# Reordering the per-step work lists of the ScalarE and TensorE blocks in the pipelined round

A Trainium2 kernel in raw Bass, reviewed for correctness before it was run.

## The reference

~~~python
import numpy as np
import jax
import jax.numpy as jnp
def _softmax(x, axis=-1):
    return jax.nn.softmax(x, axis=axis)
def _gelu(x):
    return jax.nn.gelu(x, approximate=True)
def _silu(x):
    return jax.nn.silu(x)
def _sigmoid(x):
    return jax.nn.sigmoid(x)
def _layernorm(x, axis=-1, eps=1e-05):
    m = jnp.mean(x, axis=axis, keepdims=True)
    v = jnp.var(x, axis=axis, keepdims=True)
    return (x - m) / jnp.sqrt(v + eps)
def _scatter_add(tgt, idx, src, axis=0):
    return tgt.at[idx].add(src)
def _segment_sum(src, seg, n):
    return jax.ops.segment_sum(src, seg, n)
kernel_name = 'mk_prb_d2_jaxref_r8_318fe0'
def setup_inputs(seed: int=0):
    np.random.seed(seed)
    _w = jnp.asarray
    def _L0_attn_setup():
        import jax, jax.numpy as jnp
        import numpy as np
        HEADS = 4
        DIM_HEAD = 32
        EPS = 1e-05
        key = jax.random.key(seed)
        ks = jax.random.split(key, 6)
        b, n, dim = (8, 512, 128)
        hidden = HEADS * DIM_HEAD
        x = jax.random.normal(ks[0], (b, n, dim), dtype=jnp.float32)
        gamma = jnp.ones((1, 1, dim), dtype=jnp.float32)
        beta = jnp.zeros((1, 1, dim), dtype=jnp.float32)
        w_qkv = jax.random.normal(ks[1], (dim, hidden * 3), dtype=jnp.float32) / np.sqrt(dim)
        w_out = jax.random.normal(ks[2], (hidden, dim), dtype=jnp.float32) / np.sqrt(hidden)
        b_out = jnp.zeros((dim,), dtype=jnp.float32)
        return {'x': x, 'gamma': gamma, 'beta': beta, 'w_qkv': w_qkv, 'w_out': w_out, 'b_out': b_out}
    _L0_attn_in = _L0_attn_setup()
    def _L0_ffn_setup():
        import jax, jax.numpy as jnp
        import numpy as np
        DIM = 128
        HIDDEN = 256
        N_EXPERTS = 8
        TOP_K = 2
        EPS = 1e-06
        def rms_norm(x, scale, eps=EPS):
            ms = jnp.mean(jnp.square(x.astype(jnp.float32)), axis=-1, keepdims=True)
            s = scale.astype(jnp.float32) * jax.lax.rsqrt(ms + eps)
            return x * s.astype(x.dtype)
        def moe_linear(xf, ids, W):
            E = W.shape[0]
            out = jnp.zeros((xf.shape[0], W.shape[1]), dtype=xf.dtype)
            for e in range(E):
                out = out + jnp.where((ids == e)[:, None], xf @ W[e].T, 0.0)
            return out
        key = jax.random.key(seed)
        k1, k2, k3, k4 = jax.random.split(key, 4)
        x = jax.random.normal(k1, (4, 512, DIM), dtype=jnp.float32)
        norm_scale = jnp.ones((DIM,), dtype=jnp.float32)
        w_router = jax.random.normal(k2, (N_EXPERTS, DIM), dtype=jnp.float32) / np.sqrt(DIM)
        lim_up = np.sqrt(6.0 / (DIM + 2 * HIDDEN))
        w_up = jax.random.uniform(k3, (N_EXPERTS, 2 * HIDDEN, DIM), dtype=jnp.float32, minval=-lim_up, maxval=lim_up)
        lim_dn = np.sqrt(6.0 / (HIDDEN + DIM))
        w_down = jax.random.uniform(k4, (N_EXPERTS, DIM, HIDDEN), dtype=jnp.float32, minval=-lim_dn, maxval=lim_dn)
        return {'x': x, 'norm_scale': norm_scale, 'w_router': w_router, 'w_up': w_up, 'w_down': w_down}
    _L0_ffn_in = _L0_ffn_setup()
    def _L1_attn_setup():
        import math
        import jax, jax.numpy as jnp
        import numpy as np
        HEADS = 16
        DIM_HEAD = 64
        NUM_NULL_KV = 2
        ATTN_SCALE = 8.0
        LN_EPS = 1e-05
        def _alibi_slopes(heads):
            start = 2.0 ** (-2.0 ** (-(math.log2(heads) - 3.0)))
            return np.array([start * start ** i for i in range(heads)], dtype=np.float32)
        def _l2norm(t):
            return t / jnp.maximum(jnp.linalg.norm(t, axis=-1, keepdims=True), 1e-12)
        key = jax.random.key(seed)
        ks = jax.random.split(key, 5)
        b, n, dim = (4, 256, 128)
        return {'x': jax.random.normal(ks[0], (b, n, dim), dtype=jnp.float32), 'gamma': jnp.ones((dim,), dtype=jnp.float32), 'w_q': jax.random.normal(ks[1], (dim, HEADS * DIM_HEAD), dtype=jnp.float32) * 0.02, 'w_kv': jax.random.normal(ks[2], (dim, 2 * HEADS * DIM_HEAD), dtype=jnp.float32) * 0.02, 'null_kv': jax.random.normal(ks[3], (HEADS, 2 * NUM_NULL_KV, DIM_HEAD), dtype=jnp.float32), 'q_scale': jnp.ones((DIM_HEAD,), dtype=jnp.float32), 'k_scale': jnp.ones((DIM_HEAD,), dtype=jnp.float32), 'w_out': jax.random.normal(ks[4], (HEADS * DIM_HEAD, dim), dtype=jnp.float32) * 0.02}
    _L1_attn_in = _L1_attn_setup()
    def _L1_ffn_setup():
        import jax, jax.numpy as jnp
        import numpy as np
        N_EXPERTS = 8
        N_GROUP = 4
        TOPK_GROUP = 2
        TOP_K = 2
        HIDDEN = 128
        INTER = 256
        B, S = (1, 128)
        def _grouped_topk(scores):
            T, E = scores.shape
            per_group = E // N_GROUP
            group_scores = scores.reshape(T, N_GROUP, per_group).max(-1)
            _, gidx = jax.lax.top_k(group_scores, TOPK_GROUP)
            gmask = jnp.zeros((T, N_GROUP), scores.dtype).at[jnp.arange(T)[:, None], gidx].set(1.0)
            smask = jnp.repeat(gmask, per_group, axis=1)
            masked = jnp.where(smask > 0, scores, 0.0)
            topk_w, topk_ids = jax.lax.top_k(masked, TOP_K)
            topk_w = topk_w / topk_w.sum(-1, keepdims=True)
            return (topk_ids, topk_w)
        key = jax.random.key(seed)
        k1, k2, k3, k4 = jax.random.split(key, 4)
        return {'hidden_states': jax.random.normal(k1, (B, S, HIDDEN), jnp.float32), 'gate_w': jax.random.normal(k2, (N_EXPERTS, HIDDEN), jnp.float32) * 0.02, 'w13_weight': jax.random.normal(k3, (N_EXPERTS, 2 * INTER, HIDDEN), jnp.float32) * 0.02, 'w2_weight': jax.random.normal(k4, (N_EXPERTS, HIDDEN, INTER), jnp.float32) * 0.02}
    _L1_ffn_in = _L1_ffn_setup()
    _d = {'L0_attn_x': _L0_attn_in['x'], 'L0_attn_gamma': _L0_attn_in['gamma'], 'L0_attn_beta': _L0_attn_in['beta'], 'L0_attn_w_qkv': _L0_attn_in['w_qkv'], 'L0_attn_w_out': _L0_attn_in['w_out'], 'L0_attn_b_out': _L0_attn_in['b_out'], 'L0_ffn_norm_scale': _L0_ffn_in['norm_scale'], 'L0_ffn_w_router': _L0_ffn_in['w_router'], 'L0_ffn_w_up': _L0_ffn_in['w_up'], 'L0_ffn_w_down': _L0_ffn_in['w_down'], 'L1_attn_gamma': _L1_attn_in['gamma'], 'L1_attn_w_q': _L1_attn_in['w_q'], 'L1_attn_w_kv': _L1_attn_in['w_kv'], 'L1_attn_null_kv': _L1_attn_in['null_kv'], 'L1_attn_q_scale': _L1_attn_in['q_scale'], 'L1_attn_k_scale': _L1_attn_in['k_scale'], 'L1_attn_w_out': _L1_attn_in['w_out'], 'L1_ffn_gate_w': _L1_ffn_in['gate_w'], 'L1_ffn_w13_weight': _L1_ffn_in['w13_weight'], 'L1_ffn_w2_weight': _L1_ffn_in['w2_weight']}
    _x0 = _d['L0_attn_x']
    _d['L0_attn_x'] = jax.random.normal(jax.random.fold_in(jax.random.key(seed), 1), (8, 256, 128), dtype=_x0.dtype)
    del _x0
    return _d
def reference(L0_attn_x, L0_attn_gamma, L0_attn_beta, L0_attn_w_qkv, L0_attn_w_out, L0_attn_b_out, L0_ffn_norm_scale, L0_ffn_w_router, L0_ffn_w_up, L0_ffn_w_down, L1_attn_gamma, L1_attn_w_q, L1_attn_w_kv, L1_attn_null_kv, L1_attn_q_scale, L1_attn_k_scale, L1_attn_w_out, L1_ffn_gate_w, L1_ffn_w13_weight, L1_ffn_w2_weight):
    def _L0_attn_ref(x, gamma, beta, w_qkv, w_out, b_out):
        import jax, jax.numpy as jnp
        import numpy as np
        HEADS = 4
        DIM_HEAD = 32
        EPS = 1e-05
        b, n, dim = x.shape
        mean = jnp.mean(x, axis=2, keepdims=True)
        var = jnp.var(x, axis=2, keepdims=True)
        xn = (x - mean) / jnp.sqrt(var + EPS) * gamma + beta
        qkv = jnp.einsum('bnc,ck->bnk', xn, w_qkv)
        q, k, v = jnp.split(qkv, 3, axis=2)
        def to_heads(t):
            return t.reshape(b, n, HEADS, DIM_HEAD)
        q, k, v = (to_heads(q), to_heads(k), to_heads(v))
        q = q * DIM_HEAD ** (-0.5)
        k = jax.nn.softmax(k, axis=1)
        context = jnp.einsum('bnhd,bnhe->bhde', k, v)
        out = jnp.einsum('bhde,bnhd->bnhe', context, q)
        out = out.reshape(b, n, HEADS * DIM_HEAD)
        out = jnp.einsum('bnk,kc->bnc', out, w_out) + b_out
        return out + x
    def _L0_ffn_ref(x, norm_scale, w_router, w_up, w_down):
        import jax, jax.numpy as jnp
        import numpy as np
        DIM = 128
        HIDDEN = 256
        N_EXPERTS = 8
        TOP_K = 2
        EPS = 1e-06
        def rms_norm(x, scale, eps=EPS):
            ms = jnp.mean(jnp.square(x.astype(jnp.float32)), axis=-1, keepdims=True)
            s = scale.astype(jnp.float32) * jax.lax.rsqrt(ms + eps)
            return x * s.astype(x.dtype)
        def moe_linear(xf, ids, W):
            E = W.shape[0]
            out = jnp.zeros((xf.shape[0], W.shape[1]), dtype=xf.dtype)
            for e in range(E):
                out = out + jnp.where((ids == e)[:, None], xf @ W[e].T, 0.0)
            return out
        B, S, D = x.shape
        skip = x
        xn = rms_norm(x, norm_scale)
        scores = (xn @ w_router.T).astype(jnp.float32)
        scores_topk, idx = jax.lax.top_k(scores, TOP_K)
        weights = jax.nn.softmax(scores_topk, axis=-1)
        xf = jnp.broadcast_to(xn[..., None, :], (B, S, TOP_K, D)).reshape(-1, D)
        ids = idx.reshape(-1)
        up = moe_linear(xf, ids, w_up)
        u, gate = jnp.split(up, 2, axis=-1)
        h = u * jax.nn.silu(gate)
        down = moe_linear(h, ids, w_down)
        down = down.reshape(B, S, TOP_K, D)
        out = jnp.sum(down * weights[..., None].astype(down.dtype), axis=-2)
        return out + skip
    def _L1_attn_ref(x, gamma, w_q, w_kv, null_kv, q_scale, k_scale, w_out):
        import math
        import jax, jax.numpy as jnp
        import numpy as np
        HEADS = 16
        DIM_HEAD = 64
        NUM_NULL_KV = 2
        ATTN_SCALE = 8.0
        LN_EPS = 1e-05
        def _alibi_slopes(heads):
            start = 2.0 ** (-2.0 ** (-(math.log2(heads) - 3.0)))
            return np.array([start * start ** i for i in range(heads)], dtype=np.float32)
        def _l2norm(t):
            return t / jnp.maximum(jnp.linalg.norm(t, axis=-1, keepdims=True), 1e-12)
        b, n, dim = x.shape
        mu = jnp.mean(x, axis=-1, keepdims=True)
        var = jnp.mean(jnp.square(x - mu), axis=-1, keepdims=True)
        xn = (x - mu) * jax.lax.rsqrt(var + LN_EPS) * gamma
        q = (xn @ w_q).reshape(b, n, HEADS, DIM_HEAD).transpose(0, 2, 1, 3)
        kv = xn @ w_kv
        k, v = jnp.split(kv, 2, axis=-1)
        k = k.reshape(b, n, HEADS, DIM_HEAD).transpose(0, 2, 1, 3)
        v = v.reshape(b, n, HEADS, DIM_HEAD).transpose(0, 2, 1, 3)
        nkv = null_kv.reshape(HEADS, NUM_NULL_KV, 2, DIM_HEAD)
        nk = jnp.broadcast_to(nkv[:, :, 0][None], (b, HEADS, NUM_NULL_KV, DIM_HEAD))
        nv = jnp.broadcast_to(nkv[:, :, 1][None], (b, HEADS, NUM_NULL_KV, DIM_HEAD))
        k = jnp.concatenate([nk, k], axis=2)
        v = jnp.concatenate([nv, v], axis=2)
        q = _l2norm(q) * q_scale
        k = _l2norm(k) * k_scale
        sim = jnp.einsum('bhid,bhjd->bhij', q, k) * ATTN_SCALE
        j = n + NUM_NULL_KV
        rows = jnp.arange(n)
        cols = jnp.arange(j)
        dist = -jnp.abs(cols[None, :] - (rows[:, None] + NUM_NULL_KV)).astype(sim.dtype)
        slopes = jnp.asarray(_alibi_slopes(HEADS))
        sim = sim + dist[None, None] * slopes[None, :, None, None]
        causal_mask = cols[None, :] > rows[:, None] + NUM_NULL_KV
        neg = -jnp.finfo(sim.dtype).max
        sim = jnp.where(causal_mask[None, None], neg, sim)
        attn = jax.nn.softmax(sim, axis=-1)
        out = jnp.einsum('bhij,bhjd->bhid', attn, v)
        out = out.transpose(0, 2, 1, 3).reshape(b, n, HEADS * DIM_HEAD)
        return out @ w_out
    def _L1_ffn_ref(hidden_states, gate_w, w13_weight, w2_weight):
        import jax, jax.numpy as jnp
        import numpy as np
        N_EXPERTS = 8
        N_GROUP = 4
        TOPK_GROUP = 2
        TOP_K = 2
        HIDDEN = 128
        INTER = 256
        B, S = (1, 128)
        def _grouped_topk(scores):
            T, E = scores.shape
            per_group = E // N_GROUP
            group_scores = scores.reshape(T, N_GROUP, per_group).max(-1)
            _, gidx = jax.lax.top_k(group_scores, TOPK_GROUP)
            gmask = jnp.zeros((T, N_GROUP), scores.dtype).at[jnp.arange(T)[:, None], gidx].set(1.0)
            smask = jnp.repeat(gmask, per_group, axis=1)
            masked = jnp.where(smask > 0, scores, 0.0)
            topk_w, topk_ids = jax.lax.top_k(masked, TOP_K)
            topk_w = topk_w / topk_w.sum(-1, keepdims=True)
            return (topk_ids, topk_w)
        Bm, Sm, H = hidden_states.shape
        x = hidden_states.reshape(-1, H)
        T = x.shape[0]
        scores = jax.nn.softmax(x @ gate_w.T, axis=-1)
        topk_ids, topk_w = _grouped_topk(scores)
        combine = jnp.zeros((T, N_EXPERTS), x.dtype).at[jnp.arange(T)[:, None], topk_ids].add(topk_w)
        gu = jnp.einsum('th,eih->tei', x, w13_weight)
        gate, up = (gu[..., :INTER], gu[..., INTER:])
        act = jax.nn.silu(gate) * up
        act = act * combine[:, :, None]
        out = jnp.einsum('tei,ehi->th', act, w2_weight)
        return out.reshape(Bm, Sm, H)
    x = L0_attn_x
    xn = _layernorm(x, axis=-1)
    x = x + _L0_attn_ref(xn, L0_attn_gamma, L0_attn_beta, L0_attn_w_qkv, L0_attn_w_out, L0_attn_b_out) + _L0_ffn_ref(xn, L0_ffn_norm_scale, L0_ffn_w_router, L0_ffn_w_up, L0_ffn_w_down)
    xn = _layernorm(x, axis=-1)
    x = x + _L1_attn_ref(xn, L1_attn_gamma, L1_attn_w_q, L1_attn_w_kv, L1_attn_null_kv, L1_attn_q_scale, L1_attn_k_scale, L1_attn_w_out) + _L1_ffn_ref(xn, L1_ffn_gate_w, L1_ffn_w13_weight, L1_ffn_w2_weight)
    return x
_drawn_inputs = setup_inputs
def setup_inputs(seed=0):
    import zlib
    import numpy as np
    out = dict(_drawn_inputs(seed))
    spreads = {'L0_attn_gamma': (1.0, 0.6),
     'L0_attn_beta': (0.0, 0.1),
     'L0_attn_b_out': (0.0, 0.1),
     'L0_ffn_norm_scale': (1.0, 0.567),
     'L1_attn_gamma': (1.0, 0.6),
     'L1_attn_q_scale': (1.0, 0.6),
     'L1_attn_k_scale': (1.0, 0.6)}
    factors = {'L1_attn_w_q': 3.581,
     'L1_attn_w_kv': 2.904,
     'L1_attn_null_kv': 3.992,
     'L1_ffn_gate_w': 8.0,
     'L1_ffn_w13_weight': 8.0,
     'L1_ffn_w2_weight': 8.0}
    for name, (base, spread) in spreads.items():
        noise = np.random.default_rng([zlib.crc32(name.encode()), seed]).standard_normal(out[name].shape)
        drawn = base * np.exp(spread * noise) if base else spread * noise
        out[name] = jnp.asarray(drawn.astype(out[name].dtype))
    for name, factor in factors.items():
        out[name] = (out[name] * factor).astype(out[name].dtype)
    return out
~~~

## The kernel before

This version passed the check below.

Parts that the change does not touch are left out, as marked.

~~~python
from contextlib import ExitStack
import numpy as np
import concourse.bass as bass
from concourse import mybir
F32 = mybir.dt.float32
F32R = mybir.dt.float32r
U32 = mybir.dt.uint32
ALU = mybir.AluOpType
ACT = mybir.ActivationFunctionType
AX = mybir.AxisListType
P = 128
B, S, D = 8, 256, 128
T = S // P
E = 8
HID = 256
HB = HID // P
H0, DH0 = 4, 32
H1, DH1 = 16, 64
HD1 = H1 * DH1
HP = H1 // 2
NULL = 2
KEYS = NULL + S
SIM_SCALE = 8.0
GROUPS = 4
LN_EPS, RMS_EPS = 1e-5, 1e-6
HALF = 8
STEPS = T * HP
ROUND = STEPS + 6
PIECES = 2 * ROUND
NULL_PARTS = (0, 32, 64)
NULL_ROWS = 96
FAR = 1e38
# ... lines 33 to 59 left out
def build(nc, x, w_small, w_up0, w_dn0, w_qkv1, w_out1, w_up1, w_dn1, null_k, null_v, consts, distance, out):
    ctx = ExitStack()
    with ctx:
        def sb(name, shape, dt=F32):
            return ctx.enter_context(nc.sbuf_tensor(name, shape, dt))
        def bank(name):
            return ctx.enter_context(nc.psum_tensor(name, [P, 512], F32))
        def sem(name):
            return ctx.enter_context(nc.semaphore(name))
# ... lines 69 to 177 left out
        QKT = [f"qkT{n}" for n in range(8)]
        PROJ = [f"proj{n}" for n in range(8)]
        TURNS = QKT[:4] + [x for n in range(4) for x in (f"qkT{n + 4}", f"v{n}")]
        SS = lambda n: [f"ss{n}", f"floor{n}"]
        LN = lambda r: [f"stats{r}", f"aggr{r}"]
        TOP = lambda r: [f"{n}{r}" for n in ("max", "idx", "idxf")]
# ... lines 184 to 229 left out
        def in_round(b, steps, m0=True, m1=True, f0=True, f1=True, h=True):
            for p in range(ROUND):
                for step in steps:
                    step(b, p, m0, m1, f0, f1, h)
        def heads(step):
            return lambda b, p, m0, m1, f0, f1, h: step(b, p, m0, m1) if h else None
        def experts(step):
            return lambda b, p, m0, m1, f0, f1, h: step(b, p, m0, m1)
        def fronts(front0, front1):
# ... lines 239 to 245 left out
            return piece(0), piece(1)
        def all_rounds(engine, *steps):
            in_round(-1, steps, m1=False, h=False)
            with engine.Fori(0, B - 2) as b:
# ... lines 250 to 285 left out
        def _(pool):
# ... lines 287 to 323 left out
            def front1(b, k):
# ... lines 325 to 351 left out
                if k == PIECES - 1:
                    pool.wait_ge(*act_f1.at(b, "xfh1"))
                    pool.wait_ge(*pe_moe[1].at(b - 1, f"u{E - 1}"))
                    nc.gpsimd.tensor_tensor(xf_l[1][:], xfT[:], xf_h[1][:].bitcast(F32), ALU.subtract)\
                        .then_inc(*pool_f1("xfl1"))
            def scores(b, p, m0, m1):
                if 1 <= p <= STEPS:
                    p1 = p - 1
# ... lines 360 to 381 left out
            nc.gpsimd.tensor_tensor(up_l[1][:].rearrange("p e n -> p (e n)"), raw_up[1],
                                    up_h[1][:].rearrange("p e n -> p (e n)").bitcast(F32), ALU.subtract)\
                .then_inc(up_lo[1], 1)
            front = fronts(front0, front1)
            all_rounds(pool, heads(scores), front[0], front[1])
        @block.scalar
        def _(act):
# ... lines 389 to 404 left out
                    nc.scalar.activation(keT, b_front[:, S:2 * S], ACT.Exp, bias=nkmax[:], accum_out=ksum[:, 0:1])\
                        .then_inc(*act_f0("kexp"))
                if k == 14:
                    act.wait_ge(*pe_f0.at(b, "vk0"))
                    nc.scalar.activation(vk[:].rearrange("p a t d -> p (a t d)"), b_front[:], ACT.Copy).then_inc(*act_f0("vk"))
                if k == 16:
                    act.wait_ge(*pe_f0.at(b, "mix"))
                    nc.scalar.activation(mix[:], b_front[:, 0:D], ACT.Copy).then_inc(*act_f0("mix"))
                if k == 36:
                    act.wait_ge(*dve_f0.at(b, "gap"))
                    nc.scalar.activation(tw[0][:, 1], tw[0][:, 0], ACT.Exp).then_inc(*act_f0("topexp"))
                if k == 17:
                    act.wait_ge(*pe_moe[0].at(b - 1, f"u{E - 1}"))
                    act.wait_ge(*act_f0.at(b, "xfT"))
                    nc.scalar.activation(xf_h[0][:], xfT[:], ACT.Copy).then_inc(*act_f0("xfh"))
            def front1(b, k):
                if k == 24:
                    act.wait_ge(*pe_f0.at(b + 1, "out0"))
                    act.wait_ge(*pool_f0.at(b + 1, "xfl"))
                    act.wait_ge(*pe_f1.at(b, "T1"))
                    nc.scalar.activation(xaT[:], b_front[:, 0:S], ACT.Copy, scale=gamma1).then_inc(*act_f1("xaT1"))
                    nc.scalar.activation(xfT[:], b_front[:, S:2 * S], ACT.Copy).then_inc(*act_f1("xfT1"))
                if k == 25:
                    act.wait_ge(*dve_f1.at(b, "nrmax"))
                    for t in range(T):
                        nc.scalar.activation(prob[:, t], rt[1][:, t], ACT.Exp, bias=tw[1][:, 0, t:t + 1],
                                             accum_out=tw[1][:, 1, t:t + 1]).then_inc(*act_f1(f"rexp{t}"))
                if k == 19 and isinstance(b, int) and b == 0:
                    biases(range(6, H1))
                    act.wait_ge(nv_in, 48)
                    act.wait_ge(nv_zero, 1)
                    for row in NULL_PARTS:
                        rows = slice(row, row + NULL * HALF)
                        nc.scalar.activation(nvbd[rows], raw_nv[rows], ACT.Copy).then_inc(nv_high, 1)
                if 26 <= k < 34:
                    n = k - 26
                    act.wait_ge(*pe_f1.at(b, f"proj{n}"))
                    if n == 0:
                        act.wait_ge(up_lo[1], 1)
                        act.wait_ge(*pe_f1.at(b - 1, "qkT7"))
                    part = qk[:, n // 4, n // 2 % 2, n % 2 * 512:n % 2 * 512 + 512]
                    nc.scalar.activation(part, proj_bank(b, n)[:], ACT.Copy).then_inc(*act_f1(f"proj{n}"))
                    act.wait_ge(*act_f1.at(b, f"proj{n}"))
                    act.wait_ge(*(dve_f1.at(b, f"ss{n - 1}") if n else dve_f1.at(b - 1, "ss7")))
                    nc.scalar.activation(sq[:], part, ACT.Square).then_inc(*act_f1(f"sq{n}"))
                if 34 <= k < 42:
                    n = k - 34
                    w, t, g = n // 4, n // 2 % 2, n % 2
                    act.wait_ge(*pe_f1.at(b, f"qkT{n}"))
                    if n == 0:
                        act.wait_ge(qscale_set, 2)
                        act.wait_ge(up_lo[0], 4)
                        act.wait_ge(*pe_heads.at(b - 1, f"simB{STEPS - 1}"))
                    dst = kT[:, 4 * g:4 * g + 4, NULL + t * P:NULL + (t + 1) * P] if w else qT[:, 4 * g:4 * g + 4, t * P:(t + 1) * P]
                    nc.scalar.activation(dst,
                                         turn_bank(f"qkT{n}")[:].rearrange("p (h q) -> p h q", h=4), ACT.Copy,
                                         **({} if w else {"scale": qscale[:]})).then_inc(*act_f1(f"qkT{n}"))
                if 38 <= k < 42:
                    n = k - 38
                    act.wait_ge(*pe_f1.at(b, f"v{n}"))
                    if n == 0:
                        act.wait_ge(nv_set, 1)
                        act.wait_ge(*pe_heads.at(b - 1, f"pv{STEPS - 1}"))
                    nc.scalar.activation(v[:, n // 2, n % 2 * 512:n % 2 * 512 + 512], turn_bank(f"v{n}")[:], ACT.Copy)\
                        .then_inc(*act_f1(f"v{n}"))
                if k == PIECES - 1:
                    act.wait_ge(*act_f1.at(b, "xfT1"))
                    act.wait_ge(*pe_moe[1].at(b - 1, f"u{E - 1}"))
                    nc.scalar.activation(xf_h[1][:], xfT[:], ACT.Copy).then_inc(*act_f1("xfh1"))
            def tanh(b, p, m0, m1):
                for half in halves_at(p, 7) if m1 else []:
                    act.wait_ge(*(pe_heads.at(b, f"op{half - 1}") if half else pe_heads.at(b - 1, f"op{STEPS // 4 - 1}")))
                    act.wait_ge(*pe_heads.at(b, f"pvn{half}"))
                    nc.scalar.activation(oT[:].rearrange("p a q -> p (a q)"), b_pv[:], ACT.Copy)\
                        .then_inc(*act_heads(f"oT{half}"))
                for layer, e in experts_at(p, m0, m1):
                    act.wait_ge(*pe_moe[layer].at(b + 1 - layer, f"g{e}"))
                    if e < 2:
                        l1, b1, e1 = expert_before(b + 1 - layer, layer, 0)
                        act.wait_ge(*dve_moe[l1].at(b1, f"hid{E - 2 + e}"))
                    else:
                        act.wait_ge(*dve_moe[layer].at(b + 1 - layer, f"hid{e - 2}"))
                    nc.scalar.activation(th[e % 2][:], b_gate[:], ACT.Tanh, scale=0.5).then_inc(*act_moe[layer](f"th{e}"))
            def scores(b, p, m0, m1):
                qt = p // HP
                n = NULL + P * (qt + 1)
                if p < STEPS:
                    for i, ab in enumerate("AB"):
                        h = 2 * (p % HP) + i
                        act.wait_ge(*dve_heads.at(b, f"sim{ab}{p}"))
                        nc.scalar.activation(prb[p % 2][:, i, 0:n], prb[p % 2][:, i, 0:n], ACT.Exp, scale=-1.0,
                                             bias=mneg[:, qt, h:h + 1], accum_out=lsum[:, qt, h:h + 1])\
                            .then_inc(*act_heads(f"exp{ab}{p}"))
            def values(b, p, m0, m1):
                if 1 <= p <= STEPS:
                    p1 = p - 1
                    n1 = P * (p1 // HP + 1)
                    act.wait_ge(*pe_heads.at(b, f"prT{p1}"))
                    if p1 >= 3:
                        act.wait_ge(*pe_heads.at(b, f"pv{p1 - 3}"))
                    nc.scalar.activation(prT[p1 % 3][:, :, 0:n1], b_prT[:, 0:2 * n1].rearrange("p (a n) -> p a n", a=2),
                                         ACT.Copy).then_inc(*act_heads(f"prT{p1}"))
            def split_up0(parts):
                act.wait_ge(up0_in, 16)
                for c in parts:
                    nc.scalar.activation(quarter(up_h[0], c), quarter(raw_up[0], c), ACT.Copy).then_inc(up_hi[0], 1)
            def biases(heads):
                act.wait_ge(dist_in, 16)
                for h in heads:
                    nc.scalar.activation(bias[:, h], dist, ACT.Copy, scale=slopes()[h]).then_inc(bias_set, 1)
            for k in range(12):
                front0(0, k)
            split_up0((0, 1))
            front0(0, 12)
            split_up0((2, 3))
            for k in range(13, 15):
                front0(0, k)
            biases(range(0, 6))
            for k in range(15, 18):
                front0(0, k)
            act.wait_ge(up1_in, 16)
            nc.scalar.activation(up_h[1][:].rearrange("p e n -> p (e n)"), raw_up[1], ACT.Copy).then_inc(up_hi[1], 1)
            for k in range(18, PIECES):
                front0(0, k)
            front = fronts(front0, front1)
            all_rounds(act, experts(tanh), heads(scores), front[0], heads(values), front[1])
        @block.vector
        def _(dve):
            for prog in (dve_f0, dve_f1, *dve_moe, dve_heads):
                dve.sem_inc(prog.sem, 2 * prog.per)
            nc.vector.memset(gpad[:], -1.0).then_inc(pad_set, 1)
            def layer_norm_stats(b, f, r, src):
                for t in range(T):
                    ins = nc.vector.bn_stats(stats[r][:, t], src[:, t])
                ins.then_inc(*f(f"stats{r}"))
                dve.wait_ge(*f.at(b, f"stats{r}"))
                dve.sem_inc(dve_met, 1)
                for t in range(T):
                    ins = nc.vector.bn_aggr(mv[r][:, t], stats[r][:, t])
                ins.then_inc(*f(f"aggr{r}"))
            def normalise(dst, src, r):
                for t in range(T):
                    ins = nc.vector.tensor_scalar(dst[:, t], src[:, t], mv[r][:, t, 0:1], rstd[r][:, t:t + 1],
                                                  ALU.subtract, ALU.mult)
                return ins
            def top2_max(b, f, i, src):
                for t in range(T):
                    ins = nc.vector.max(top[i][:, t], src[:, t])
                ins.then_inc(*f(f"max{i}"))
                dve.wait_ge(*f.at(b, f"max{i}"))
                dve.sem_inc(dve_met, 1)
                for t in range(T):
                    ins = nc.vector.max_index(topi[i][:, t], top[i][:, t], src[:, t])
                ins.then_inc(*f(f"idx{i}"))
            def top2_float(b, f, i):
                dve.wait_ge(*f.at(b, f"idx{i}"))
                nc.vector.tensor_copy(topf[i][:], topi[i][:, :, 0:2]).then_inc(*f(f"idxf{i}"))
            def weigh(b, f, i, w):
                for k in range(2):
                    for t in range(T):
                        ins = nc.vector.tensor_scalar(one[i][:, k, t], iota8, topf[i][:, t, k:k + 1], w(k, t),
                                                      ALU.is_equal, ALU.mult)
                ins.then_inc(*f(f"one{i}"))
            def combine(b, f, i):
                dve.wait_ge(*dve_moe[i].at(b - 1, f"y{E - 1}"))
                dve.wait_ge(*f.at(b, f"one{i}"))
                nc.vector.tensor_tensor(cw[i][:], one[i][:, 0], one[i][:, 1], ALU.add).then_inc(*f(f"cw{i}"))
            def front0(b, k):
                if k == 0:
                    dve.wait_ge(x_loaded, b * 16 + 32)
                    layer_norm_stats(b, dve_f0, 0, x_in)
                if k == 2:
                    dve.wait_ge(*pool_f0.at(b, "rstd0"))
                    normalise(xn, x_in, 0).then_inc(*dve_f0("xn0"))
                if k == 4:
                    dve.wait_ge(*dve_f0.at(b, "xn0"))
                    layer_norm_stats(b, dve_f0, 1, xn)
                if k == 6:
                    dve.wait_ge(*pool_f0.at(b, "rstds"))
                    dve.wait_ge(*pe_f1.at(b - 2, "T1"))
                    normalise(tin, xn, 1)
                if k == 7:
                    for t in range(T):
                        ins = nc.vector.tensor_scalar(tin[:, T + t], xn[:, t], rstd[1][:, T + t:T + t + 1], None, ALU.mult)
                    ins.then_inc(*dve_f0("tin0"))
                if k == 11:
                    dve.wait_ge(*pe_f0.at(b, "qk0"))
                    nc.vector.tensor_reduce(nkmax[:], b_front[:, S:2 * S], AX.X, ALU.max, negate=True)\
                        .then_inc(*dve_f0("nkmax"))
                if k == 13:
                    dve.wait_ge(*act_f0.at(b, "kexp"))
                    nc.vector.reciprocal(ksum[:, 1:2], ksum[:, 0:1]).then_inc(*dve_f0("rksum"))
                    dve.wait_ge(*dve_f0.at(b, "rksum"))
                    nc.vector.tensor_scalar(qsT[:], b_front[:, 0:S], ksum[:, 1:2], float(DH0) ** -0.5, ALU.mult, ALU.mult)\
                        .then_inc(*dve_f0("qsT"))
                if k == 15:
                    dve.wait_ge(const_in, 16)
                    dve.wait_ge(*pe_f0.at(b, "ctx"))
                    nc.vector.tensor_tensor(ctxT[:], b_front[:, 0:P], head_mask, ALU.mult).then_inc(*dve_f0("ctxT"))
                if k == 18:
                    dve.wait_ge(*pool_f0.at(b, "start0"))
                    dve.wait_ge(*pe_f0.at(b, "out0"))
                    nc.vector.tensor_tensor(start0[:].rearrange("p t d -> p (t d)"), b_front[:, 0:S],
                                            start0[:].rearrange("p t d -> p (t d)"), ALU.add).then_inc(*dve_f0("out0"))
                    nc.vector.tensor_copy(rt[0][:].rearrange("p t e -> p (t e)"), b_front[:, S:S + T * E])\
                        .then_inc(*dve_f0("rt0"))
                if k == 34:
                    dve.wait_ge(*dve_f0.at(b, "rt0"))
                    dve.sem_inc(dve_met, 1)
                    top2_max(b, dve_f0, 0, rt[0])
                    top2_float(b, dve_f0, 0)
                    nc.vector.tensor_tensor(tw[0][:, 0], top[0][:, :, 1], top[0][:, :, 0], ALU.subtract)\
                        .then_inc(*dve_f0("gap"))
                if k == 37:
                    dve.wait_ge(*act_f0.at(b, "topexp"))
                    nc.vector.tensor_scalar(tw[0][:, 2], tw[0][:, 1], 1.0, None, ALU.add).then_inc(*dve_f0("den0"))
                    dve.wait_ge(*dve_f0.at(b, "den0"))
                    nc.vector.reciprocal(tw[0][:, 3], tw[0][:, 2]).then_inc(*dve_f0("w1_0"))
                    dve.wait_ge(*dve_f0.at(b, "w1_0"))
                    nc.vector.tensor_tensor(tw[0][:, 4], tw[0][:, 3], tw[0][:, 1], ALU.mult).then_inc(*dve_f0("w2_0"))
                    nc.vector.tensor_scalar(tw[0][:, 5], tw[0][:, 3], 0.5, None, ALU.mult).then_inc(*dve_f0("w1h"))
                    dve.wait_ge(*dve_f0.at(b, "w2_0"))
                    nc.vector.tensor_scalar(tw[0][:, 6], tw[0][:, 4], 0.5, None, ALU.mult).then_inc(*dve_f0("w2h"))
                if k == 38:
                    dve.wait_ge(*dve_f0.at(b, "w2h"))
                    weigh(b, dve_f0, 0, lambda k, t: tw[0][:, 5 + k, t:t + 1])
                    combine(b, dve_f0, 0)
            def front1(b, k):
                if k == 17:
                    dve.wait_ge(*dve_moe[0].at(b, f"y{E - 1}"))
                    layer_norm_stats(b, dve_f1, 2, acc0)
                if k == 19:
                    dve.wait_ge(*pool_f1.at(b, "rstd2"))
                    dve.wait_ge(*pe_f0.at(b + 1, "T0"))
                    normalise(tin[:, T:2 * T], acc0, 2).then_inc(*dve_f1("xn1"))
                if k == 20:
                    dve.wait_ge(*dve_f1.at(b, "xn1"))
                    layer_norm_stats(b, dve_f1, 3, tin[:, T:2 * T])
                if k == 22:
                    dve.wait_ge(*pool_f1.at(b, "rstd3"))
                    normalise(tin, tin[:, T:2 * T], 3).then_inc(*dve_f1("tin1"))
                if k == 25:
                    dve.wait_ge(*pe_f1.at(b, "logit1"))
                    nc.vector.tensor_copy(rt[1][:].rearrange("p t e -> p (t e)"), b_front[:, 0:T * E]).then_inc(*dve_f1("rt1"))
                    dve.wait_ge(*dve_f1.at(b, "rt1"))
                    nc.vector.tensor_reduce(tw[1][:, 0], rt[1][:], AX.X, ALU.max, negate=True).then_inc(*dve_f1("nrmax"))
                if 27 <= k < 35:
                    n = k - 27
                    dve.wait_ge(*act_f1.at(b, f"sq{n}"))
                    part = ss[:, n // 4, n // 2 % 2, n % 2 * 8:n % 2 * 8 + 8]
                    nc.vector.tensor_reduce(part, sq[:].rearrange("p (h d) -> p h d", h=8), AX.X, ALU.add).then_inc(*dve_f1(f"ss{n}"))
# ... lines 656 to 726 left out
            def expert_out(b, layer, e, m0, p):
# ... lines 728 to 745 left out
                ins.then_inc(*f(f"y{e}"))
            def outputs(b, p, m0, m1):
                for layer, e in experts_at(p - 1, m0, m1):
                    expert_out(b + 1 - layer, layer, e, m0, p)
# ... lines 750 to 752 left out
            def sums(b, p, m0, m1):
                if p < STEPS:
                    qt, h = p // HP, 2 * (p % HP)
                    dve.wait_ge(*act_heads.at(b, f"expB{p}"))
                    nc.vector.reciprocal(rl[:, qt, h:h + 2], lsum[:, qt, h:h + 2]).then_inc(*dve_heads(f"rl{p}"))
            def gates(b, p, m0, m1):
                for layer, e in experts_at(p, m0, m1):
                    expert_gate(b + 1 - layer, layer, e)
            def scores(b, p, m0, m1):
                qt = p // HP
                n = NULL + P * (qt + 1)
# ... lines 764 to 831 left out
            for i in range(2):
                ch = slice(i * DH1, (i + 1) * DH1)
                nc.vector.tensor_copy(kT[ch, :, 0:NULL], turned[ch, :, i]).then_inc(null_dve, 1)
            front = fronts(front0, front1)
            all_rounds(dve, heads(scores), experts(gates), experts(outputs), experts(hidden), heads(sums), front[0], front[1])
        @block.tensor
        def _(pe):
# ... lines 839 to 906 left out
                        pe.wait_ge(qkv_in, 16)
                    project(proj_bank(b, n), n // 2 % 2, n // 4 * HD1 + n % 2 * 512).then_inc(*pe_f1(f"proj{n}"))
                if 34 <= k < 42:
                    n = k - 34
                    w, t, g = n // 4, n // 2 % 2, n % 2
                    turn_bank_free(b, f"qkT{n}")
                    pe.wait_ge(*pool_f1.at(b, f"nrm{n}"))
                    for i in range(4):
                        hp = 4 * g + i
                        ins = nc.tensor.transpose(turn_bank(f"qkT{n}")[:, i * P:(i + 1) * P], qk[:, w, t, hp * P:(hp + 1) * P], ident)
                    ins.then_inc(*pe_f1(f"qkT{n}"))
                if 38 <= k < 42:
                    n = k - 38
                    turn_bank_free(b, f"v{n}")
                    project(turn_bank(f"v{n}"), n // 2, 2 * HD1 + n % 2 * 512).then_inc(*pe_f1(f"v{n}"))
            def expert_up(b, layer, e, name):
                if e == 0 and name == "g":
                    pe.wait_ge(up_lo[layer], 1 if layer else 4)
                    pe.wait_ge(*(pool_f1.at(b, "xfl1") if layer else pool_f0.at(b, "xfl")))
                l1, b1, e1 = expert_before(b, layer, e)
                ps, free = {"g": (b_gate, "ga"), "u": (b_up, "hid")}[name]
                pe.wait_ge(*dve_moe[l1].at(b1, f"{free}{e1}"))
                c = HID if (name == "g") == (layer == 0) else 0
                for a in range(HB):
                    cs = slice(c + a * P, c + (a + 1) * P)
                    ins = matmul3(ps[:, a * S:(a + 1) * S], up_h[layer][:, e, cs], up_l[layer][:, e, cs],
                                  xf_h[layer][:], xf_l[layer][:])
                ins.then_inc(*pe_moe[layer](f"{name}{e}"))
            def shared_bank_free(b, steps):
                for p in steps:
                    for half in halves_at(p, 6):
                        pe.wait_ge(*dve_heads.at(b, f"pnT{half}"))
                    for half in halves_at(p, 8):
                        pe.wait_ge(*dve_heads.at(b, f"add{half}"))
            def expert_down(b, layer, e, p, h):
                if e == 0:
                    pe.wait_ge((dn0_in, dn1_in)[layer], 16)
                l1, b1, e1 = expert_before(b, layer, e)
                pe.wait_ge(*dve_moe[l1].at(b1, f"y{e1}"))
                if h:
                    shared_bank_free(b - 1 + layer, [p - 1, p])
                pe.wait_ge(*dve_moe[layer].at(b, f"hid{e}"))
                for t in range(T):
                    for a in range(HB):
                        ins = nc.tensor.matmul(b_y[:, t * D:(t + 1) * D], hid[e % 2][:, a, t * P:(t + 1) * P], down[layer][:, e, a],
                                               start=(a == 0), stop=(a == HB - 1), skip_group_check=True)
                ins.then_inc(*pe_moe[layer](f"dn{e}"))
            def outputs(b, p, m0, m1):
                for layer, e in experts_at(p - 1, m0, m1):
                    expert_down(b + 1 - layer, layer, e, p, m1)
            def gates(b, p, m0, m1):
                for layer, e in experts_at(p, m0, m1):
                    expert_up(b + 1 - layer, layer, e, "g")
            def ups(b, p, m0, m1):
                for layer, e in experts_at(p, m0, m1):
                    expert_up(b + 1 - layer, layer, e, "u")
            def scores(b, p, m0, m1):
                qt = p // HP
                toks = slice(qt * P, (qt + 1) * P)
                if halves_at(p, 6) + halves_at(p, 8):
                    shared_bank_free(b, [p - 2])
                    layer, e = [x for q in range(p - 1) for x in experts_at(q, m0, m1)][-1]
                    pe.wait_ge(*dve_moe[layer].at(b + 1 - layer, f"y{e}"))
                for half in halves_at(p, 6):
                    pe.wait_ge(*pool_heads.at(b, f"pnl{4 * half + 3}"))
                    nc.tensor.transpose(b_y[0:NULL_ROWS, D:D + P], pn3[:].bitcast(F32), ident).then_inc(*pe_heads(f"pnT{half}"))
                for half in halves_at(p, 8):
                    pe.wait_ge(wout_in, 16)
                    pe.wait_ge(*act_heads.at(b, f"oT{half}"))
                    for i in range(4):
                        ins = nc.tensor.matmul(b_y[:, 0:D], oT[:, i], wout1[:, half % 2 * 4 + i], start=(i == 0), stop=(i == 3))
                    ins.then_inc(*pe_heads(f"op{half}"))
                if p < STEPS:
                    hp = p % HP
                    if p == 0:
                        pe.wait_ge(null_dve, 6)
                        pe.wait_ge(*act_f1.at(b, "v3"))
                    for i, ab in enumerate("AB"):
                        ch = slice(i * DH1, (i + 1) * DH1)
                        if p:
                            pe.wait_ge(*dve_heads.at(b, f"sim{ab}{p - 1}"))
                        else:
                            pe.wait_ge(*dve_heads.at(b - 1, f"sim{ab}{STEPS - 1}"))
                        n = NULL + P * (qt + 1)
                        nc.tensor.matmul(b_sim[i][:, 0:n], qT[ch, hp, toks], kT[ch, hp, 0:n], start=True, stop=True)\
                            .then_inc(*pe_heads(f"sim{ab}{p}"))
            def values(b, p, m0, m1):
                if 1 <= p <= STEPS:
                    p1 = p - 1
                    nc1 = p1 // HP + 1
                    pe.wait_ge(*(act_heads.at(b, f"prT{p1 - 1}") if p1 else act_heads.at(b - 1, f"prT{STEPS - 1}")))
                    pe.wait_ge(*dve_heads.at(b, f"norm{p1}"))
                    for i in range(2):
                        for c in range(nc1):
                            ins = nc.tensor.transpose(b_prT[:, (i * nc1 + c) * P:(i * nc1 + c + 1) * P],
                                                      prb[p1 % 2][:, i, NULL + c * P:NULL + (c + 1) * P], ident)
                    ins.then_inc(*pe_heads(f"prT{p1}"))
                if 3 <= p < STEPS + 3:
                    p3 = p - 3
                    q3 = p3 // HP
                    if p3 % 4 == 0:
                        pe.wait_ge(*(act_heads.at(b, f"oT{p3 // 4 - 1}") if p3 else act_heads.at(b - 1, f"oT{STEPS // 4 - 1}")))
                    if p3 == 0:
                        pe.wait_ge(*act_f1.at(b, "v3"))
                    pe.wait_ge(*act_heads.at(b, f"prT{p3}"))
                    at = p3 % 4 * P
                    for c in range(q3 + 1):
                        for i in range(2):
                            h = 2 * (p3 % HP) + i
                            ins = nc.tensor.matmul(b_pv[i * DH1:(i + 1) * DH1, at:at + P], v[:, c, h * DH1:(h + 1) * DH1],
                                                   prT[p3 % 3][:, i, c * P:(c + 1) * P], start=(p3 % 4 == 0 and c == 0),
                                                   stop=False, skip_group_check=True)
                    ins.then_inc(*pe_heads(f"pv{p3}"))
                for half in halves_at(p, 6):
                    pe.wait_ge(*dve_heads.at(b, f"pnT{half}"))
                    for i in range(4):
                        ins = nc.tensor.matmul(b_pv[:, i * P:(i + 1) * P], nvbd[:, half % 2, i * P:(i + 1) * P], pnT[:], start=False,
                                               stop=(i == 3), skip_group_check=True)
                    ins.then_inc(*pe_heads(f"pvn{half}"))
            for k in range(PIECES):
                front0(0, k)
            pe.wait_ge(null_dve, 4)
            nc.tensor.transpose(b_pv[:, 0:NULL * H1], nkw[:].rearrange("p a d -> p (a d)"), ident[0:NULL * H1, 0:NULL * H1])\
                .then_inc(null_pe, 1)
            front = fronts(front0, front1)
            all_rounds(pe, heads(scores), experts(gates), experts(outputs), experts(ups), front[0], front[1], heads(values))
def table(widths):
    out, at = {}, 0
    for name, n in widths:
        out[name] = (at, n)
        at += n
    return out, at
SMALL, SMALL_COLS = table([("wq0", P), ("wk0", P), ("wv0", P), ("wout0", D), ("router0", E), ("router1", E), ("b_out", D),
                           ("gamma0", 1), ("beta0", 1), ("rms", 1), ("gamma1", 1), ("qs2", 1), ("ks2", 1)])
CONST, CONST_COLS = table([("ident", P), ("ones", P), ("head_mask", P), ("iota8", E)])
def constants():
    c = np.zeros((P, CONST_COLS), np.float32)
    def put(name, a):
        at, n = CONST[name]
        c[:, at:at + n] = a
    row = np.arange(P)[:, None]
    put("ident", np.eye(P))
    put("ones", 1.0)
    put("head_mask", (row // DH0) == (np.arange(P)[None, :] // DH0))
    put("iota8", np.arange(E)[None, :])
    return c
def distances():
    d = P + NULL + np.arange(P)[:, None] - np.arange(KEYS)[None, :]
    return np.where(d < 0, np.float32(FAR), d.astype(np.float32))
def kernel(**inputs):
    import numpy as _np
    import concourse.bacc as _bacc
    from concourse import mybir as _mybir
    from concourse.bass_utils import run_bass_kernel_spmd as _run
    a = {k: _np.asarray(v) for k, v in inputs.items()}
    qkv0 = a["L0_attn_w_qkv"]
    parts = {
        "wq0": qkv0[:, 0:P], "wk0": qkv0[:, P:2 * P], "wv0": qkv0[:, 2 * P:3 * P], "wout0": a["L0_attn_w_out"],
        "router0": a["L0_ffn_w_router"].T, "router1": a["L1_ffn_gate_w"].T,
        "b_out": _np.broadcast_to(a["L0_attn_b_out"][None, :], (P, D)),
        "gamma0": a["L0_attn_gamma"].reshape(D, 1), "beta0": a["L0_attn_beta"].reshape(D, 1),
        "rms": a["L0_ffn_norm_scale"].reshape(D, 1), "gamma1": a["L1_attn_gamma"].reshape(D, 1),
        "qs2": _np.concatenate([a["L1_attn_q_scale"]] * 2).reshape(P, 1),
        "ks2": _np.concatenate([a["L1_attn_k_scale"]] * 2).reshape(P, 1),
    }
    null = a["L1_attn_null_kv"].reshape(H1, NULL, 2, DH1)
    null_k = null[:, :, 0].reshape(H1 * NULL, DH1)
    null_v = _np.zeros((HALF, NULL, T, HALF, DH1), null.dtype)
    for h in range(H1):
        null_v[h % HALF, :, h // HALF, h % HALF] = null[h, :, 1]
    arrays = {
        "x": a["L0_attn_x"],
        "w_small": _np.concatenate([parts[n] for n in SMALL], axis=1),
        "w_up0": a["L0_ffn_w_up"].transpose(2, 0, 1).reshape(D, -1),
        "w_dn0": a["L0_ffn_w_down"].reshape(E, D, HB, P).transpose(3, 0, 2, 1).reshape(P, -1),
        "w_qkv1": _np.concatenate([a["L1_attn_w_q"], a["L1_attn_w_kv"]], axis=1),
        "w_out1": a["L1_attn_w_out"].reshape(HP, P, D).transpose(1, 0, 2).reshape(P, -1),
        "w_up1": a["L1_ffn_w13_weight"].transpose(2, 0, 1).reshape(D, -1),
        "w_dn1": a["L1_ffn_w2_weight"].reshape(E, D, HB, P).transpose(3, 0, 2, 1).reshape(P, -1),
        "null_k": _np.concatenate([null_k, null_k], axis=1),
        "null_v": null_v.reshape(HALF * NULL, -1),
        "consts": constants(),
        "distance": distances(),
    }
    arrays = {n: _np.ascontiguousarray(v) for n, v in arrays.items()}
    nc = _bacc.Bacc("TRN2", target_bir_lowering=False, num_devices=1)
    args = [nc.dram_tensor(n, v.shape, _mybir.dt.from_np(v.dtype), kind="ExternalInput").ap() for n, v in arrays.items()]
    args.append(nc.dram_tensor("result", (B, S, D), _mybir.dt.float32, kind="ExternalOutput").ap())
    build(nc, *args)
    r = _run(nc, [arrays], core_ids=[0])
    return r.results[0]["result"]
~~~

## The change

Each round interleaves attention heads, experts and the two front-end pieces of later batches on ScalarE, VectorE and TensorE. The change reorders the steps given to `all_rounds` on two engines. ScalarE issues its first front piece ahead of the score exponentials, so projection evacuation starts sooner. TensorE issues the probability transposes and value matmuls ahead of its second front piece, so the heads' chain is served earlier.

~~~diff
--- before.py
+++ after.py
@@ -526,9 +526,9 @@
             nc.scalar.activation(up_h[1][:].rearrange("p e n -> p (e n)"), raw_up[1], ACT.Copy).then_inc(up_hi[1], 1)
             for k in range(18, PIECES):
                 front0(0, k)
             front = fronts(front0, front1)
-            all_rounds(act, experts(tanh), heads(scores), front[0], heads(values), front[1])
+            all_rounds(act, experts(tanh), front[0], heads(scores), heads(values), front[1])
         @block.vector
         def _(dve):
             for prog in (dve_f0, dve_f1, *dve_moe, dve_heads):
                 dve.sem_inc(prog.sem, 2 * prog.per)
@@ -1028,9 +1028,9 @@
             pe.wait_ge(null_dve, 4)
             nc.tensor.transpose(b_pv[:, 0:NULL * H1], nkw[:].rearrange("p a d -> p (a d)"), ident[0:NULL * H1, 0:NULL * H1])\
                 .then_inc(null_pe, 1)
             front = fronts(front0, front1)
-            all_rounds(pe, heads(scores), experts(gates), experts(outputs), experts(ups), front[0], front[1], heads(values))
+            all_rounds(pe, heads(scores), experts(gates), experts(outputs), experts(ups), front[0], heads(values), front[1])
 def table(widths):
     out, at = {}, 0
     for name, n in widths:
         out[name] = (at, n)
~~~

## The check

The check is the build for the chip, then a run in the instruction-level simulator with its race detector on. The run must end, and the outputs must be finite and agree with the reference within bounds. The ways it can end:

A. it passes
B. a data race: two accesses to the same memory (SBUF, PSUM or DRAM) that nothing orders, a PSUM bank conflict among them
C. a semaphore race: a wait that different increments can meet, or an increment or clear that is not ordered with a wait and can change what the wait sees
D. deadlock or hang: instructions wait on each other for ever, whether the build finds the cycle, the simulator stops, or the run times out
E. NaN or inf turns up in an output or on the way
F. wrong values: finite, but they differ from the reference by more than the check allows
G. a read of memory that was never written or still holds another tile's data, or an access out of bounds
H. the build refuses the kernel: no space, an operand or instruction that the hardware rules do not allow, or a check of the builder such as low-precision accumulation
I. the chip stops the program with an error

## The review, before the run

The change alters only program order inside two in-order instruction streams. No operand, shape, bank or dtype changes. The main risk is therefore a cycle of waits. The Trainium skill's "Trainium Architecture — The Big Picture" says that each engine runs its own stream and that engines meet only through semaphores, so a blocked wait holds everything behind it.

**Semaphore counts.** Each program's increments keep their relative order.
- On ScalarE, `act_heads` is still bumped as `oT`, `exp`, `prT`. `act_f0` and `act_f1` still go piece by piece.
- On TensorE, `pe_heads` is still bumped by `scores` and then `values`, and `pe_f1` by increasing `k`.
- The counts per round are unchanged, so `at(b, name)` still names the same increment.

**Buffers.** These stay guarded by explicit waits, whatever the list order.
- `prb` is guarded by `sim`, `exp` and `norm`.
- `prT` is guarded by `pv{p1 - 3}`.
- `b_prT` is guarded by `act_heads` `prT{p1 - 1}`.
- `b_pv` is guarded by `oT`.
- `kT` and `v` are guarded by `simB15` and `pv15`.
- `sq` is guarded by `ss{n - 1}`.

No data race or bank conflict follows from the new order.

**TensorE move.** `values(p)` waits on `dve_heads` `norm{p-1}` and on ScalarE's `prT{p-2}` and `prT{p-3}`, and at some steps also on ScalarE's `oT` and `v3` and on `dve_heads` `pnT`. None of these needs TensorE's piece `2p+1`. Delaying that piece behind `values` closes no loop.

**ScalarE move.** The helper `fronts` is not shown. However, `PIECES = 2 * ROUND` and the waits fit piece `k = 2p + i` on every engine: `y7` of layer 0 appears at p = 8 and is used at k = 17. At step p the orders are now:
- ScalarE: tanh, piece 2p, exp(p), prT, piece 2p+1.
- VectorE: scores, gates, outputs, hidden, `sums(p)`, piece 2p, piece 2p+1.

VectorE's `sums` contains `dve.wait_ge(*act_heads.at(b, f"expB{p}"))` for `p < STEPS` (16). So VectorE's piece 2p cannot start before ScalarE's exp(p). With the new order, exp(p) cannot start before ScalarE's piece 2p ends. Any even ScalarE piece with k ≤ 30 that needs VectorE's piece of the same k would close a loop.

The visible even pieces:
- k = 14 and k = 16 wait for TensorE's `vk0` and `mix`. Their natural VectorE sources are `qsT` (k = 13) and `ctxT` (k = 15), both in the step before. Safe.
- k = 24 waits for `T1`, which needs `tin1` from k = 22. Safe.
- k = 26 is n = 0 and waits for `ss7` of the previous batch. Safe.
- k = 28 is n = 2. After copying `proj2`, it runs `act.wait_ge(*(dve_f1.at(b, f"ss{n - 1}") if n else ...))`, which is `ss1`. VectorE issues `ss{n}` under `if 27 <= k < 35: n = k - 27`, so `ss1` is issued at k = 28. This is the same piece.

At p = 14:
- ScalarE sits in piece 28 waiting for `ss1`, with `expA14` and `expB14` queued behind it.
- VectorE sits in `sums(14)` waiting for `expB14`, with the `ss1` reduction queued behind it in piece 28.

Neither can move, and no third engine increments either value. Step p = 15 has the same shape at k = 30, where ScalarE wants `ss3` and VectorE issues it at k = 30.

The old order emitted exp(14) before piece 28. VectorE then passed `sums`, ran `ss1` and released `sq`.

The opening `in_round(-1, ..., h=False)` has no heads, so neither exp nor `sums` exists there and it completes. The first trip of the `Fori`, b = 0, has heads and also runs the next batch's front pieces, so it should stop at p = 14. The single `sq` buffer is what makes the wait necessary.

**Numerics and initialisation.** Nothing changes here, and the build sees the same instructions.

**Least trusted place:** ScalarE's even front pieces in the projection range, now ahead of `heads(scores)`.

Chances: A 3%, B 1%, C 1%, D 93%, E 0.5%, F 0.5%, G 0.5%, H 0.3%, I 0.2%.

Forecast: D.

## The result

The version deadlocked.

~~~text
DeadlockException: Deadlock detected!
simulate(): machine quiescent with 12 timeline(s) still parked — deadlock:
  core 0 I-1449: parked on SemWait { wait: SyncWait { sync_type: semaphore, id: 137, ant_name: Some("dve_f1"), wait_mode: sem_ge_reg, wait_value: None, wait_reg: Some("Activation_tmp_1446") }, receive_overhead_ns: 8 }
  core 0 I-1451: parked on DeviceAcquire { device: Engine { engine: Activation, component: WAIT_STAGE }, role: OTHER, parts: DeviceParts { mask: 65535, mode: 0 } }
  core 0 I-3194: parked on SemWait { wait: SyncWait { sync_type: semaphore, id: 146, ant_name: Some("act_heads"), wait_mode: sem_ge_reg, wait_value: None, wait_reg: Some("DVE_tmp_3191") }, receive_overhead_ns: 7 }
  core 0 I-3196: parked on DeviceAcquire { device: Engine { engine: DVE, component: WAIT_STAGE }, role: OTHER, parts: DeviceParts { mask: 65535, mode: 0 } }
  core 0 I-509: parked on SemWait { wait: SyncWait { sync_type: semaphore, id: 137, ant_name: Some("dve_f1"), wait_mode: sem_ge_reg, wait_value: None, wait_reg: Some("Pool_tmp_506") }, receive_overhead_ns: 35 }
  core 0 I-511: parked on DeviceAcquire { device: Engine { engine: Pool, component: WAIT_STAGE }, role: OTHER, parts: DeviceParts { mask: 65535, mode: 0 } }
  core 0 I-5505: parked on DeviceAcquire { device: Engine { engine: PE, component: WAIT_STAGE }, role: OTHER, parts: DeviceParts { mask: 65535, mode: 0 } }
  core 0 I-5505: parked on SemWait { wait: SyncWait { sync_type: semaphore, id: 135, ant_name: Some("act_f1"), wait_mode: sem_ge_reg, wait_value: None, wait_reg: Some("PE_tmp_5502") }, receive_overhead_ns: 29 }
  core 0 I-5507: parked on DeviceAcquire { device: Engine { engine: PE, component: WAIT_STAGE }, role: OTHER, parts: DeviceParts { mask: 65535, mode: 0 } }
  core 0 I-6947: parked on SemWait { wait: SyncWait { sync_type: semaphore, id: 145, ant_name: Some("dve_heads"), wait_mode: sem_ge_reg, wait_value: None, wait_reg: Some("SP_tmp_92") }, receive_overhead_ns: 0 }
  Core 0: DVE waits for ACT, ACT waits for DVE.
  The program has branches, so an instruction said to be still to come may never run.
  Core 0: DVE is stuck at I-3194 (Reciprocal, kernel.py:757): act_heads (Sem146) is 147 and must be >= 149. ACT I-1052 (Activation, kernel.py:495) adds 1 on each pass of its loop, and ACT is stuck in that loop at I-1449; 155 more instructions would add to it.
  Core 0: ACT is stuck at I-1449 (Activation, kernel.py:449): dve_f1 (Sem137) is 136 and must be >= 137. DVE I-2871 (BNStats, kernel.py:538) adds 1 on each pass of its loop, and DVE is stuck in that loop at I-3194; 83 more instructions would add to it.
[cut]
~~~

## The repair

A later version passed the same check. Against the failing version:

~~~diff
--- before.py
+++ after.py
@@ -521,19 +521,19 @@
                 front0(0, k)
             biases(range(0, 6))
             for k in range(15, 18):
                 front0(0, k)
             act.wait_ge(up1_in, 16)
             nc.scalar.activation(up_h[1][:].rearrange("p e n -> p (e n)"), raw_up[1], ACT.Copy).then_inc(up_hi[1], 1)
             for k in range(18, PIECES):
                 front0(0, k)
             front = fronts(front0, front1)
-            all_rounds(act, experts(tanh), front[0], heads(scores), heads(values), front[1])
+            all_rounds(act, experts(tanh), heads(scores), front[0], heads(values), front[1])
         @block.vector
         def _(dve):
             for prog in (dve_f0, dve_f1, *dve_moe, dve_heads):
                 dve.sem_inc(prog.sem, 2 * prog.per)
             nc.vector.memset(gpad[:], -1.0).then_inc(pad_set, 1)
             def layer_norm_stats(b, f, r, src):
                 for t in range(T):
                     ins = nc.vector.bn_stats(stats[r][:, t], src[:, t])
                 ins.then_inc(*f(f"stats{r}"))
@@ -1023,19 +1023,19 @@
                         ins = nc.tensor.matmul(b_pv[:, i * P:(i + 1) * P], nvbd[:, half % 2, i * P:(i + 1) * P], pnT[:], start=False,
                                                stop=(i == 3), skip_group_check=True)
                     ins.then_inc(*pe_heads(f"pvn{half}"))
             for k in range(PIECES):
                 front0(0, k)
             pe.wait_ge(null_dve, 4)
             nc.tensor.transpose(b_pv[:, 0:NULL * H1], nkw[:].rearrange("p a d -> p (a d)"), ident[0:NULL * H1, 0:NULL * H1])\
                 .then_inc(null_pe, 1)
             front = fronts(front0, front1)
-            all_rounds(pe, heads(scores), experts(gates), experts(outputs), experts(ups), front[0], heads(values), front[1])
+            all_rounds(pe, front[0], heads(scores), experts(gates), experts(outputs), experts(ups), heads(values), front[1])
 def table(widths):
     out, at = {}, 0
     for name, n in widths:
         out[name] = (at, n)
         at += n
     return out, at
 SMALL, SMALL_COLS = table([("wq0", P), ("wk0", P), ("wv0", P), ("wout0", D), ("router0", E), ("router1", E), ("b_out", D),
                            ("gamma0", 1), ("beta0", 1), ("rms", 1), ("gamma1", 1), ("qs2", 1), ("ks2", 1)])
 CONST, CONST_COLS = table([("ident", P), ("ones", P), ("head_mask", P), ("iota8", E)])
~~~

## Which parts matter

Each of these was run through the same check:

- only the part of the repair at lines 530 to 530 (from `all_rounds(act, experts(tanh), front[0], heads(scores), heads(values),`) of the failing version: passed the check
- only the part of the repair at lines 1032 to 1032 (from `all_rounds(pe, heads(scores), experts(gates), experts(outputs), expert`) of the failing version: deadlocked, as before

## Why

Two in-order streams each wait for an increment that lies further down the other's stream.

**Code order on ScalarE.** The changed list is `experts(tanh), front[0], heads(scores), heads(values), front[1]`. With front piece k = 2p in `front[0]`, step p = 14 runs piece 28 ahead of the score exponentials of p = 14. Piece 28 is n = 2 in `if 26 <= k < 34`. It copies `proj2`, then waits for `dve_f1.at(b, f"ss{n - 1}")`, which is `ss1`, before the Square into `sq`. The tool's ACT line, `kernel.py:449`, is that Square.

**Code order on VectorE.** The list there is unchanged: `heads(sums)` comes before `front[0]`. `sums(14)` waits for `act_heads.at(b, f"expB{p}")`. The reduction that increments `ss1` is piece 28 on VectorE (`n = k - 27`), after `sums(14)`. The tool's DVE line, `kernel.py:757`, is the `reciprocal` in `sums`.

So ScalarE stands in piece 28 and waits for `ss1`, which VectorE would issue after `sums(14)`. VectorE stands in `sums(14)` and waits for `expB14`, which ScalarE would issue after piece 28.

**The count.** A round of `act_heads` holds 4 `oT`, 32 `exp` and 16 `prT`, which is 52. Suppose it starts at two rounds' worth, 104, as `dve.sem_inc(prog.sem, 2 * prog.per)` does for VectorE's own programs. The opening round has no heads, so the first loop trip starts at 104. By ScalarE's piece 28 it has added:

- `exp` for p = 0 to 13: 28
- `prT0` to `prT12`: 13
- `oT0` and `oT1`: 2

That is 104 + 43 = 147, the value printed. `expA14` would give 148 and `expB14` 149, the value demanded. The stop is therefore at p = 14 of the first trip with heads. `dve_f1` is 136 against 137, so the awaited `ss1` would be its very next increment.

Pool also waits for `dve_f1`, PE for `act_f1` and SP for `dve_heads`. These fit engines held up by the stopped pair, and the part of the message shown names only the DVE and ACT cycle.

**The repair.** Line 530 puts `heads(scores)` back before `front[0]` on ScalarE. `expA14` and `expB14` then issue before piece 28. VectorE passes `sums(14)`, issues `ss1`, and the Square can run. The run of that line alone passed. It cures the fault, because it breaks the cycle without removing or weakening any wait.

Line 1032 has nothing to do with it. Alone it deadlocked as before. It is a further reordering on TensorE, which moves `front[0]` to the head of the list, and not a return to the earlier order. The run with only line 530 repaired keeps the changed TensorE order (`front[0], heads(values), front[1]`) and passed, so the original TensorE move was harmless.

**Not settled.** `fronts`, `at`, `halves_at` and ScalarE's initial increment are not printed, so k = 2p, the two `oT` increments by that point and the 104 are inferred. They fit the printed 147 and 149 exactly. The length of a `dve_f1` round cannot be counted, because lines 656 to 726 are left out.

## On a chip

It would hang on a chip too: the code makes each engine wait for an increment placed behind the other engine's wait, whatever the timing. The Trainium skill's "Debugging Trainium Hangs" lists an unsatisfiable set of semaphore waits among the usual causes of a kernel-level hang. No chip run is shown.

## The review in hindsight

The review was right, including the place, the step and, if the inferred 104 holds, the trip. What decided it was lining up both engines' lists for one step p and asking which even ScalarE pieces need VectorE's piece of the same k, given that `sums(p)` now stands between them. It then worked out the offset between `26 <= k < 34` on ScalarE and `27 <= k < 35` on VectorE. ScalarE's n = 2 at k = 28 wants `ss1`, and VectorE issues `ss1` at k = 28. The pair it named, `ss1` against `expB14`, is the pair in the tool's message.

It took the mapping k = 2p + i from `PIECES = 2 * ROUND` and the visible waits, since `fronts` is not printed. The printed `act_heads` values bear this out.

A small gap: k = 24 was closed on `T1` alone, without following its other waits, `out0` and `xfl`. This did not affect the forecast. The passing run with only line 530 repaired does not test that piece in the new order, but in the failing run ScalarE had already got past it when it stopped in piece 28. The TensorE move was judged harmless, and that same run supports it.

## What to carry to other kernels

When a step list is reordered on one engine, set it beside the unchanged lists of the engines it exchanges semaphores with. For one step, write each wait and each increment in stream order. A cycle exists where each engine's wait stands ahead of the increment that the other needs, even though every count per round is unchanged. Look hardest at single buffers such as `sq`, whose reuse waits tie an engine to another engine's work in the same step. When a change moves two lists, test each move alone: here only one of them mattered.
